# Stacking the fp16 query and key parts through a DRAM spill buffer, with fewer, larger DMAs

A Trainium2 kernel in raw Bass, reviewed for correctness before it was run.

## The reference

~~~python
import numpy as np
import jax
import jax.numpy as jnp
def _softmax(x, axis=-1):
    return jax.nn.softmax(x, axis=axis)
def _gelu(x):
    return jax.nn.gelu(x, approximate=True)
def _silu(x):
    return jax.nn.silu(x)
def _sigmoid(x):
    return jax.nn.sigmoid(x)
def _layernorm(x, axis=-1, eps=1e-05):
    m = jnp.mean(x, axis=axis, keepdims=True)
    v = jnp.var(x, axis=axis, keepdims=True)
    return (x - m) / jnp.sqrt(v + eps)
def _scatter_add(tgt, idx, src, axis=0):
    return tgt.at[idx].add(src)
def _segment_sum(src, seg, n):
    return jax.ops.segment_sum(src, seg, n)
kernel_name = 'mk_adj_seq_d4_adj_r2_ac4776'
def setup_inputs(seed: int=0):
    np.random.seed(seed)
    _w = jnp.asarray
    def _rec_inputs():
        import jax
        import jax.numpy as jnp
        _gk = jax.random.key(seed)
        x = -0.0005207 + 1.001 * jax.random.normal(jax.random.fold_in(_gk, 1), (8, 1024, 256), jnp.float32)
        _a = jax.random.bernoulli(jax.random.fold_in(_gk, 2), 0.00390625, (8, 1024, 1024))
        _a = jnp.logical_or(_a, jnp.swapaxes(_a, -1, -2))
        _a = jnp.logical_or(_a, jnp.eye(1024, dtype=bool))
        _af = _a.astype(jnp.float32)
        _af = _af * jax.random.uniform(jax.random.fold_in(_gk, 3), (8, 1024, 1024), jnp.float32, 0.05, 1)
        adj = _af
        return (x, adj)
    x, adj = _rec_inputs()
    def _L0_gnn_setup():
        import jax, jax.numpy as jnp
        import numpy as np
        NUM_HEADS = 8
        EPS = 1e-09
        key = jax.random.key(seed)
        ks = jax.random.split(key, 8)
        B, N, D = (2, 1024, 256)
        s = 1.0 / np.sqrt(D)
        x = jax.random.normal(ks[0], (B, N, D), dtype=jnp.float32)
        adjacency = jax.random.uniform(ks[1], (B, N, N), dtype=jnp.float32)
        W_q = jax.random.normal(ks[2], (D, D), dtype=jnp.float32) * s
        W_k = jax.random.normal(ks[3], (D, D), dtype=jnp.float32) * s
        W_v = jax.random.normal(ks[4], (D, D), dtype=jnp.float32) * s
        b_q = jnp.zeros((D,), jnp.float32)
        b_k = jnp.zeros((D,), jnp.float32)
        b_v = jnp.zeros((D,), jnp.float32)
        w_g = jax.random.normal(ks[5], (2 * D,), dtype=jnp.float32) * (1.0 / np.sqrt(2 * D))
        b_g = jnp.zeros((), jnp.float32)
        return {'x': x, 'adjacency': adjacency, 'W_q': W_q, 'b_q': b_q, 'W_k': W_k, 'b_k': b_k, 'W_v': W_v, 'b_v': b_v, 'w_g': w_g, 'b_g': b_g}
    _L0_gnn_all = _L0_gnn_setup()
    _L0_gnn_in = {k: v for k, v in _L0_gnn_all.items() if k in ('W_q', 'b_q', 'W_k', 'b_k', 'W_v', 'b_v', 'w_g', 'b_g')}
    del _L0_gnn_all
    def _L1_gnn_setup():
        import jax, jax.numpy as jnp
        import numpy as np
        BS, N, H = (8, 1024, 256)
        NEG_INF = -1000000000.0
        LEAKY_SLOPE = 0.01
        key = jax.random.key(seed)
        ks = jax.random.split(key, 8)
        feats = jax.random.normal(ks[0], (BS, N, H), dtype=jnp.float32)
        adj = jax.random.randint(ks[1], (BS, N, N), 0, 2).astype(jnp.float32)
        adj = jnp.maximum(adj, jnp.eye(N, dtype=jnp.float32)[None])
        s = 1.0 / np.sqrt(H)
        return {'feats': feats, 'adj_mat': adj, 'fc_w': jax.random.normal(ks[2], (H, H), dtype=jnp.float32) * s, 'fc_b': jax.random.normal(ks[3], (H,), dtype=jnp.float32) * s, 'q_w': jax.random.normal(ks[4], (1, H), dtype=jnp.float32) * s, 'q_b': jax.random.normal(ks[5], (1,), dtype=jnp.float32) * s, 'k_w': jax.random.normal(ks[6], (1, H), dtype=jnp.float32) * s, 'k_b': jax.random.normal(ks[7], (1,), dtype=jnp.float32) * s}
    _L1_gnn_all = _L1_gnn_setup()
    _L1_gnn_in = {k: v for k, v in _L1_gnn_all.items() if k in ('fc_w', 'fc_b', 'q_w', 'q_b', 'k_w', 'k_b')}
    del _L1_gnn_all
    def _L2_gnn_setup():
        import jax, jax.numpy as jnp
        import numpy as np
        import math
        D_MODEL = 256
        NHEAD = 8
        HEAD_DIM = D_MODEL // NHEAD
        LN_EPS = 1e-05
        def _layernorm(x, g, b):
            mu = jnp.mean(x, axis=-1, keepdims=True)
            var = jnp.mean(jnp.square(x - mu), axis=-1, keepdims=True)
            return (x - mu) * jax.lax.rsqrt(var + LN_EPS) * g + b
        key = jax.random.key(seed)
        ks = jax.random.split(key, 12)
        B, N, D = (4, 1024, D_MODEL)
        s = 1.0 / math.sqrt(D)
        inp = {'hidden': jax.random.normal(ks[0], (B, N, D), jnp.float32), 'adjacency': (jax.random.uniform(ks[1], (B, N, N)) > 0.98).astype(jnp.float32), 'Wq': jax.random.normal(ks[2], (D, D), jnp.float32) * s, 'bq': jnp.zeros((D,), jnp.float32), 'Wk': jax.random.normal(ks[3], (D, D), jnp.float32) * s, 'bk': jnp.zeros((D,), jnp.float32), 'Wv': jax.random.normal(ks[4], (D, D), jnp.float32) * s, 'bv': jnp.zeros((D,), jnp.float32), 'Wo': jax.random.normal(ks[5], (D, D), jnp.float32) * s, 'bo': jnp.zeros((D,), jnp.float32), 'g1': jnp.ones((D,), jnp.float32), 'b1': jnp.zeros((D,), jnp.float32), 'g2': jnp.ones((D,), jnp.float32), 'b2': jnp.zeros((D,), jnp.float32), 'Wf1': jax.random.normal(ks[6], (D, 4 * D), jnp.float32) * s, 'bf1': jnp.zeros((4 * D,), jnp.float32), 'Wf2': jax.random.normal(ks[7], (4 * D, D), jnp.float32) * (1.0 / math.sqrt(4 * D)), 'bf2': jnp.zeros((D,), jnp.float32)}
        return inp
    _L2_gnn_all = _L2_gnn_setup()
    _L2_gnn_in = {k: v for k, v in _L2_gnn_all.items() if k in ('Wq', 'bq', 'Wk', 'bk', 'Wv', 'bv', 'Wo', 'bo', 'g1', 'b1', 'g2', 'b2', 'Wf1', 'bf1', 'Wf2', 'bf2')}
    del _L2_gnn_all
    def _L3_gnn_setup():
        import jax, jax.numpy as jnp
        import numpy as np
        B, N, D, H = (8, 512, 256, 8)
        DK = D // H
        LN_EPS = 1e-05
        ADJ_MIN = 1e-08
        def _layer_norm(x, gamma, beta):
            mu = jnp.mean(x, axis=-1, keepdims=True)
            var = jnp.mean(jnp.square(x - mu), axis=-1, keepdims=True)
            return (x - mu) * jax.lax.rsqrt(var + LN_EPS) * gamma + beta
        key = jax.random.key(seed)
        ks = jax.random.split(key, 12)
        x = jax.random.normal(ks[0], (B, N, D), dtype=jnp.float32)
        adj = jax.random.uniform(ks[1], (B, N, N), dtype=jnp.float32)
        adj = adj / jnp.sum(adj, axis=-1, keepdims=True)
        s = 1.0 / np.sqrt(D)
        Wq = jax.random.normal(ks[2], (D, D), dtype=jnp.float32) * s
        bq = jnp.zeros((D,), dtype=jnp.float32)
        Wk = jax.random.normal(ks[3], (D, D), dtype=jnp.float32) * s
        bk = jnp.zeros((D,), dtype=jnp.float32)
        Wv = jax.random.normal(ks[4], (D, D), dtype=jnp.float32) * s
        bv = jnp.zeros((D,), dtype=jnp.float32)
        Wo = jax.random.normal(ks[5], (D, D), dtype=jnp.float32) * s
        bo = jnp.zeros((D,), dtype=jnp.float32)
        gamma = jnp.ones((D,), dtype=jnp.float32)
        beta = jnp.zeros((D,), dtype=jnp.float32)
        return {'x': x, 'adj': adj, 'Wq': Wq, 'bq': bq, 'Wk': Wk, 'bk': bk, 'Wv': Wv, 'bv': bv, 'Wo': Wo, 'bo': bo, 'gamma': gamma, 'beta': beta}
    _L3_gnn_all = _L3_gnn_setup()
    _L3_gnn_in = {k: v for k, v in _L3_gnn_all.items() if k in ('Wq', 'bq', 'Wk', 'bk', 'Wv', 'bv', 'Wo', 'bo', 'gamma', 'beta')}
    del _L3_gnn_all
    return {'x': x, 'adj': adj, 'L0_gnn_W_q': _L0_gnn_in['W_q'], 'L0_gnn_b_q': _L0_gnn_in['b_q'], 'L0_gnn_W_k': _L0_gnn_in['W_k'], 'L0_gnn_b_k': _L0_gnn_in['b_k'], 'L0_gnn_W_v': _L0_gnn_in['W_v'], 'L0_gnn_b_v': _L0_gnn_in['b_v'], 'L0_gnn_w_g': _L0_gnn_in['w_g'], 'L0_gnn_b_g': _L0_gnn_in['b_g'], 'L1_gnn_fc_w': _L1_gnn_in['fc_w'], 'L1_gnn_fc_b': _L1_gnn_in['fc_b'], 'L1_gnn_q_w': _L1_gnn_in['q_w'], 'L1_gnn_q_b': _L1_gnn_in['q_b'], 'L1_gnn_k_w': _L1_gnn_in['k_w'], 'L1_gnn_k_b': _L1_gnn_in['k_b'], 'L2_gnn_Wq': _L2_gnn_in['Wq'], 'L2_gnn_bq': _L2_gnn_in['bq'], 'L2_gnn_Wk': _L2_gnn_in['Wk'], 'L2_gnn_bk': _L2_gnn_in['bk'], 'L2_gnn_Wv': _L2_gnn_in['Wv'], 'L2_gnn_bv': _L2_gnn_in['bv'], 'L2_gnn_Wo': _L2_gnn_in['Wo'], 'L2_gnn_bo': _L2_gnn_in['bo'], 'L2_gnn_g1': _L2_gnn_in['g1'], 'L2_gnn_b1': _L2_gnn_in['b1'], 'L2_gnn_g2': _L2_gnn_in['g2'], 'L2_gnn_b2': _L2_gnn_in['b2'], 'L2_gnn_Wf1': _L2_gnn_in['Wf1'], 'L2_gnn_bf1': _L2_gnn_in['bf1'], 'L2_gnn_Wf2': _L2_gnn_in['Wf2'], 'L2_gnn_bf2': _L2_gnn_in['bf2'], 'L3_gnn_Wq': _L3_gnn_in['Wq'], 'L3_gnn_bq': _L3_gnn_in['bq'], 'L3_gnn_Wk': _L3_gnn_in['Wk'], 'L3_gnn_bk': _L3_gnn_in['bk'], 'L3_gnn_Wv': _L3_gnn_in['Wv'], 'L3_gnn_bv': _L3_gnn_in['bv'], 'L3_gnn_Wo': _L3_gnn_in['Wo'], 'L3_gnn_bo': _L3_gnn_in['bo'], 'L3_gnn_gamma': _L3_gnn_in['gamma'], 'L3_gnn_beta': _L3_gnn_in['beta']}
def reference(x, adj, L0_gnn_W_q, L0_gnn_b_q, L0_gnn_W_k, L0_gnn_b_k, L0_gnn_W_v, L0_gnn_b_v, L0_gnn_w_g, L0_gnn_b_g, L1_gnn_fc_w, L1_gnn_fc_b, L1_gnn_q_w, L1_gnn_q_b, L1_gnn_k_w, L1_gnn_k_b, L2_gnn_Wq, L2_gnn_bq, L2_gnn_Wk, L2_gnn_bk, L2_gnn_Wv, L2_gnn_bv, L2_gnn_Wo, L2_gnn_bo, L2_gnn_g1, L2_gnn_b1, L2_gnn_g2, L2_gnn_b2, L2_gnn_Wf1, L2_gnn_bf1, L2_gnn_Wf2, L2_gnn_bf2, L3_gnn_Wq, L3_gnn_bq, L3_gnn_Wk, L3_gnn_bk, L3_gnn_Wv, L3_gnn_bv, L3_gnn_Wo, L3_gnn_bo, L3_gnn_gamma, L3_gnn_beta):
    import jax
    import jax.numpy as jnp
    def _L0_gnn_ref(x, adjacency, W_q, b_q, W_k, b_k, W_v, b_v, w_g, b_g):
        import jax, jax.numpy as jnp
        import numpy as np
        NUM_HEADS = 8
        EPS = 1e-09
        B, N, D = x.shape
        H = NUM_HEADS
        hd = D // H
        Q = (x @ W_q + b_q).reshape(B, N, H, hd)
        K = (x @ W_k + b_k).reshape(B, N, H, hd)
        V = (x @ W_v + b_v).reshape(B, N, H, hd)
        scores = jnp.einsum('bihd,bjhd->bhij', Q, K) / jnp.sqrt(jnp.float32(hd))
        a = x @ w_g[:D]
        c = x @ w_g[D:]
        soul_bias = a[:, :, None] + c[:, None, :] + b_g
        scores = scores + (soul_bias + jnp.log(adjacency + EPS))[:, None, :, :]
        attn = jax.nn.softmax(scores, axis=-1)
        out = jnp.einsum('bhij,bjhd->bihd', attn, V).reshape(B, N, D)
        return out + x
    def _L1_gnn_ref(feats, adj_mat, fc_w, fc_b, q_w, q_b, k_w, k_b):
        import jax, jax.numpy as jnp
        import numpy as np
        BS, N, H = (8, 1024, 256)
        NEG_INF = -1000000000.0
        LEAKY_SLOPE = 0.01
        feat_proj = jnp.einsum('bnh,oh->bno', feats, fc_w) + fc_b
        q = jnp.einsum('bnh,oh->bno', feat_proj, q_w) + q_b
        k = jnp.einsum('bnh,oh->bno', feat_proj, k_w) + k_b
        logits = q + jnp.swapaxes(k, 2, 1)
        masked = logits + (1.0 - adj_mat) * NEG_INF
        masked = jnp.where(masked >= 0, masked, LEAKY_SLOPE * masked)
        atten = jax.nn.softmax(masked, axis=-1)
        out = jnp.einsum('bnm,bmh->bnh', atten, feat_proj)
        return out + feats
    def _L2_gnn_ref(hidden, adjacency, Wq, bq, Wk, bk, Wv, bv, Wo, bo, g1, b1, g2, b2, Wf1, bf1, Wf2, bf2):
        import jax, jax.numpy as jnp
        import numpy as np
        import math
        D_MODEL = 256
        NHEAD = 8
        HEAD_DIM = D_MODEL // NHEAD
        LN_EPS = 1e-05
        def _layernorm(x, g, b):
            mu = jnp.mean(x, axis=-1, keepdims=True)
            var = jnp.mean(jnp.square(x - mu), axis=-1, keepdims=True)
            return (x - mu) * jax.lax.rsqrt(var + LN_EPS) * g + b
        B, N, D = hidden.shape
        H, Hd = (NHEAD, HEAD_DIM)
        normed = _layernorm(hidden, g1, b1)
        q = (normed @ Wq + bq).reshape(B, N, H, Hd).transpose(0, 2, 1, 3)
        k = (normed @ Wk + bk).reshape(B, N, H, Hd).transpose(0, 2, 1, 3)
        v = (normed @ Wv + bv).reshape(B, N, H, Hd).transpose(0, 2, 1, 3)
        logits = jnp.einsum('bhnd,bhmd->bhnm', q, k) / math.sqrt(Hd)
        adj = adjacency[:, None, :, :]
        logits = logits + (2.0 * adj - 1.0)
        weights = jax.nn.softmax(logits, axis=-1)
        weights = weights * (0.25 + 0.75 * adj)
        weights = weights / jnp.maximum(weights.sum(axis=-1, keepdims=True), 1e-06)
        attended = jnp.einsum('bhnm,bhmd->bhnd', weights, v)
        attended = attended.transpose(0, 2, 1, 3).reshape(B, N, D)
        hidden = hidden + attended @ Wo + bo
        h2 = _layernorm(hidden, g2, b2)
        ff = jax.nn.gelu(h2 @ Wf1 + bf1, approximate=False) @ Wf2 + bf2
        return hidden + ff
    def _L3_gnn_ref(x, adj, Wq, bq, Wk, bk, Wv, bv, Wo, bo, gamma, beta):
        import jax, jax.numpy as jnp
        import numpy as np
        B, N, D, H = (8, 512, 256, 8)
        DK = D // H
        LN_EPS = 1e-05
        ADJ_MIN = 1e-08
        def _layer_norm(x, gamma, beta):
            mu = jnp.mean(x, axis=-1, keepdims=True)
            var = jnp.mean(jnp.square(x - mu), axis=-1, keepdims=True)
            return (x - mu) * jax.lax.rsqrt(var + LN_EPS) * gamma + beta
        b, n, d = x.shape
        q = (x @ Wq.T + bq).reshape(b, n, H, DK).transpose(0, 2, 1, 3)
        k = (x @ Wk.T + bk).reshape(b, n, H, DK).transpose(0, 2, 1, 3)
        v = (x @ Wv.T + bv).reshape(b, n, H, DK).transpose(0, 2, 1, 3)
        logits = jnp.einsum('bhqd,bhkd->bhqk', q, k) / np.sqrt(DK)
        logits = logits + jnp.log(jnp.clip(adj, ADJ_MIN, None))[:, None, :, :]
        attn = jax.nn.softmax(logits, axis=-1)
        out = jnp.einsum('bhqk,bhkd->bhqd', attn, v)
        out = out.transpose(0, 2, 1, 3).reshape(b, n, d)
        out = out @ Wo.T + bo
        return _layer_norm(x + out, gamma, beta)
    x = _L0_gnn_ref(x, adj, L0_gnn_W_q, L0_gnn_b_q, L0_gnn_W_k, L0_gnn_b_k, L0_gnn_W_v, L0_gnn_b_v, L0_gnn_w_g, L0_gnn_b_g)
    x = _L1_gnn_ref(x, adj, L1_gnn_fc_w, L1_gnn_fc_b, L1_gnn_q_w, L1_gnn_q_b, L1_gnn_k_w, L1_gnn_k_b)
    x = _L2_gnn_ref(x, adj, L2_gnn_Wq, L2_gnn_bq, L2_gnn_Wk, L2_gnn_bk, L2_gnn_Wv, L2_gnn_bv, L2_gnn_Wo, L2_gnn_bo, L2_gnn_g1, L2_gnn_b1, L2_gnn_g2, L2_gnn_b2, L2_gnn_Wf1, L2_gnn_bf1, L2_gnn_Wf2, L2_gnn_bf2)
    x = _L3_gnn_ref(x, adj, L3_gnn_Wq, L3_gnn_bq, L3_gnn_Wk, L3_gnn_bk, L3_gnn_Wv, L3_gnn_bv, L3_gnn_Wo, L3_gnn_bo, L3_gnn_gamma, L3_gnn_beta)
    return x
_drawn_inputs = setup_inputs
def setup_inputs(seed=0):
    import zlib
    import numpy as np
    out = dict(_drawn_inputs(seed))
    spreads = {'L0_gnn_b_q': (0.0, 0.1),
     'L0_gnn_b_k': (0.0, 0.8),
     'L0_gnn_b_v': (0.0, 0.1),
     'L2_gnn_bq': (0.0, 0.691),
     'L2_gnn_bk': (0.0, 0.8),
     'L2_gnn_bv': (0.0, 0.1),
     'L2_gnn_bo': (0.0, 0.1),
     'L2_gnn_g1': (1.0, 0.2),
     'L2_gnn_b1': (0.0, 0.1),
     'L2_gnn_g2': (1.0, 0.2),
     'L2_gnn_b2': (0.0, 0.1),
     'L2_gnn_bf1': (0.0, 0.1),
     'L2_gnn_bf2': (0.0, 0.1),
     'L3_gnn_bq': (0.0, 0.1),
     'L3_gnn_bk': (0.0, 0.8),
     'L3_gnn_bv': (0.0, 0.1),
     'L3_gnn_bo': (0.0, 0.1),
     'L3_gnn_gamma': (1.0, 0.2),
     'L3_gnn_beta': (0.0, 0.1)}
    factors = {}
    for name, (base, spread) in spreads.items():
        noise = np.random.default_rng([zlib.crc32(name.encode()), seed]).standard_normal(out[name].shape)
        drawn = base * np.exp(spread * noise) if base else spread * noise
        out[name] = jnp.asarray(drawn.astype(out[name].dtype))
    for name, factor in factors.items():
        out[name] = (out[name] * factor).astype(out[name].dtype)
    return out
~~~

## The kernel before

This version passed the check below.

Parts that the change does not touch are left out, as marked.

~~~python
from contextlib import ExitStack
import concourse.bass as bass
from concourse import mybir
P = 128
B, N, D = 8, 1024, 256
H = 8
HD = D // H
F = 4 * D
NT = N // P
DC = D // P
FC = F // P
HG = 4
UNITS = H * NT
GROUPS = UNITS // 8
PAIRS = GROUPS // 2
HALF = 512
LAG = 3
PROBS = 4
SCALE = float(HD) ** -0.5
LN_EPS = 1e-5
LOG_EPS = 1e-9
ADJ_MIN = 1e-8
NEG_INF = -1e9
LEAK = 0.01
BIG = 3.0e38
ALU = mybir.AluOpType
ACT = mybir.ActivationFunctionType
F32 = mybir.dt.float32
F16 = mybir.dt.float16
STACK = [0, 2, 3]
LAST_STEP = 8 * (GROUPS - 1) + 22
# ... lines 32 to 94 left out
        ring.add(("ffn", "xT", i), "act")
    for i in range(2 * FC):
        ring.add(("ffn", "up", i), "act")
    for i in range(4):
        ring.add(("ffn", "down", i), "dve")
    projections(ring, 3)
    projections(ring, 0)
    return ring
COLS = {}
_at = 0
for _name, _n in (("bq0", DC), ("bk0", DC), ("bq1", DC), ("bk1", DC), ("bq2", DC), ("bk2", DC), ("g1", DC),
                  ("b1", DC), ("g2", DC), ("b2", DC), ("bf1", FC), ("fcb", DC), ("kw", DC), ("wgc", DC),
                  ("bg", 1), ("qb", 1), ("kb", 1), ("sbq0", DC), ("sbq1", DC), ("sbq2", DC),
                  ("log_eps", 1), ("minus_half", NT)):
    COLS[_name] = _at
    _at += _n
NCOLS = _at
def graph_layers(nc, t):
    ctx = ExitStack()
    def sb(name, shape, dt=F32):
        return ctx.enter_context(nc.sbuf_tensor(name, shape, dt))
    def sem(name):
        return ctx.enter_context(nc.semaphore(name))
    ident = sb("ident", [P, P])
    vec = sb("vec", [P, NCOLS])
    w_qkv = [sb(f"w_qkv{a}", [P, 3, DC, D]) for a in range(3)]
    w_o = [None] + [sb(f"w_o{a}", [P, DC, D]) for a in (1, 2)]
    w_fc = sb("w_fc", [P, DC, D])
    w_up = sb("w_up", [P, DC, F])
    w_down = sb("w_down", [P, FC, D])
    rows = sb("rows", [P, 11, D])
    R_BV, R_BO, R_BF2, R_GAMMA, R_BETA, R_WGA, R_FCB, R_QW = (0, 1, 2), (None, 3, 4), 5, 6, 7, 8, 9, 10
    wide = sb("wide", [P, 2, DC, P])
    x_sb = sb("x_sb", [P, NT, D])
    ring_adj = sb("ring_adj", [P, 4, N])
    pt = sb("pt", [P, 2, 8, NT, P])
    probs = sb("probs", [P, PROBS, N])
    q_cat = sb("q_cat", [P, H, N], F16)
    k_cat = sb("k_cat", [P, H, N], F16)
    v_sb = sb("v_sb", [P, NT, D])
    col_row = sb("col_row", [P, N])
    small = sb("small", [P, 256])
    o_turned = sb("o_turned", [P, 2 * P])
    o_nat = sb("o_nat", [P, 2, D])
    o_T = sb("o_T", [P, DC, 2 * P])
    flat = pt[:, :, :, :, :].rearrange("p a b c d -> p (a b c d)")
    xT = flat[:, 0:DC * N].rearrange("p (c n) -> p c n", c=DC)
    x_next = ring_adj[:, 0:2, :].rearrange("p s (t d) -> p (s t) d", d=D)
    normed = flat[:, 2048:4096].rearrange("p (t d) -> p t d", t=NT)
    qk_f32 = flat[:, 4096:6144].rearrange("p (i n) -> p i n", i=4)
    parts = flat[:, 6144:10240].bitcast(F16).rearrange("p (w s g n) -> p w s g n", w=2, s=2, g=2)
    products = flat[:, 2048:4096].rearrange("p (t d) -> p t d", t=NT)
    featT = flat[:, 10240:12288].rearrange("p (c n) -> p c n", c=DC)
    gat_pt = flat[:, 12288:14336].rearrange("p (b m n) -> p b m n", b=2, m=NT)
    act_up = flat[:, 8192:16384].rearrange("p (f n) -> p f n", f=FC)
    sums, gated = small[:, 0:64], small[:, 64:128]
    low, low2 = small[:, 128:136], small[:, 136:144]
    recip = small[:, 144:152]
    row_add = small[:, 152:160]
    stats = small[:, 160:208].rearrange("p (t s) -> p t s", t=NT)
    mean_var = small[:, 208:224].rearrange("p (t s) -> p t s", t=NT)
    var_eps, rstd = small[:, 224:232], small[:, 232:240]
    low_units = sb("low_units", [P, PROBS])
    bank_sc = ctx.enter_context(nc.psum_tensor("bank_sc", [P, 4, HALF], F32))
    bank_tr = ctx.enter_context(nc.psum_tensor("bank_tr", [P, 3, HALF], F32))
    bank_o = ctx.enter_context(nc.psum_tensor("bank_o", [P, 2 * P], F32))
    def col(name, c=0):
        return vec[:, COLS[name] + c:COLS[name] + c + 1]
    raw = flat.rearrange("p (w c n) -> p w c n", c=DC, n=D)
    turned = [(t["L1_gnn_fc_w"], w_fc[:, :, :]), (t["L3_gnn_Wq"], w_qkv[2][:, 0]), (t["L3_gnn_Wk"], w_qkv[2][:, 1]),
              (t["L3_gnn_Wv"], w_qkv[2][:, 2]), (t["L3_gnn_Wo"], w_o[2][:, :, :])]
    w_in, id_zero, id_ready, w_turned, w_copied, consts = (sem("w_in"), sem("id_zero"), sem("id_ready"),
                                                           sem("w_turned"), sem("w_copied"), sem("consts"))
    chunks = lambda ap: ap.rearrange("(c p) n -> p c n", p=P)
    columns = [("bq0", "L0_gnn_b_q"), ("bk0", "L0_gnn_b_k"), ("bq1", "L2_gnn_bq"), ("bk1", "L2_gnn_bk"),
               ("bq2", "L3_gnn_bq"), ("bk2", "L3_gnn_bk"), ("g1", "L2_gnn_g1"), ("b1", "L2_gnn_b1"),
               ("g2", "L2_gnn_g2"), ("b2", "L2_gnn_b2"), ("bf1", "L2_gnn_bf1"), ("fcb", "L1_gnn_fc_b")]
    on_rows = [(R_BV[0], "L0_gnn_b_v"), (R_BV[1], "L2_gnn_bv"), (R_BV[2], "L3_gnn_bv"), (R_BO[1], "L2_gnn_bo"),
               (R_BO[2], "L3_gnn_bo"), (R_BF2, "L2_gnn_bf2"), (R_GAMMA, "L3_gnn_gamma"), (R_BETA, "L3_gnn_beta"),
               (R_FCB, "L1_gnn_fc_b")]
    loads = [(raw[:, i], chunks(w)) for i, (w, _) in enumerate(turned)]
    loads += [(w_qkv[0][:, i], chunks(t["L0_gnn_W_" + n])) for i, n in enumerate("qkv")]
    loads += [(w_qkv[1][:, i], chunks(t["L2_gnn_W" + n])) for i, n in enumerate("qkv")]
    loads += [(w_o[1][:, :, :], chunks(t["L2_gnn_Wo"])), (w_up[:, :, :], chunks(t["L2_gnn_Wf1"])),
              (w_down[:, :, :], chunks(t["L2_gnn_Wf2"]))]
    for name, source in columns:
        n = t[source].shape[0] // P
        loads.append((vec[:, COLS[name]:COLS[name] + n], t[source].rearrange("(c p) -> p c", p=P)))
    loads.append((vec[:, COLS["kw"]:COLS["kw"] + DC], t["L1_gnn_k_w"].rearrange("a (c p) -> p (a c)", p=P)))
    loads.append((vec[:, COLS["wgc"]:COLS["wgc"] + DC], t["L0_gnn_w_g"][D:2 * D].rearrange("(c p) -> p c", p=P)))
    loads += [(rows[:, r], t[source].partition_broadcast(P)) for r, source in on_rows]
    loads += [(rows[:, R_WGA], t["L0_gnn_w_g"][0:D].partition_broadcast(P)),
              (rows[:, R_QW], t["L1_gnn_q_w"].rearrange("a d -> (a d)").partition_broadcast(P)),
              (col("bg"), t["L0_gnn_b_g"].partition_broadcast(P)), (col("qb"), t["L1_gnn_q_b"].partition_broadcast(P)),
              (col("kb"), t["L1_gnn_k_b"].partition_broadcast(P))]
    with nc.allow_non_contiguous_dma(reason="small vectors, once"), nc.Block() as block:
        @block.sync
        def _(sp):
            for dst, src in loads:
                sp.dma_start(dst, src).then_inc(w_in, 16)
            sp.wait_ge(w_in, 16 * len(loads))
        @block.gpsimd
        def _(pool):
            pool.memset(ident[:, :], 0.0).then_inc(id_zero, 1)
            pool.wait_ge(id_zero, 1)
            pool.affine_select(out=ident[:, :], in_=ident[:, :], compare_op=ALU.not_equal, fill=1.0, base=0,
                               pattern=[[-1, P]], channel_multiplier=1).then_inc(id_ready, 1)
        @block.tensor
        def _(pe):
            pe.wait_ge(id_ready, 1)
            pe.wait_ge(w_in, 16 * len(loads))
            for i in range(len(turned)):
                if i >= 4:
                    pe.wait_ge(w_copied, i - 3)
                for ci in range(DC):
                    for co in range(DC):
                        last = pe.transpose(bank_sc[:, i % 4, (ci * DC + co) * P:(ci * DC + co + 1) * P],
                                            raw[:, i, co, ci * P:(ci + 1) * P], ident[:, :])
                last.then_inc(w_turned, 1)
        @block.vector
        def _(dve):
            dve.wait_ge(w_in, 16 * len(loads))
            for a in range(3):
                dve.tensor_scalar(vec[:, COLS[f"sbq{a}"]:COLS[f"sbq{a}"] + DC],
                                  vec[:, COLS[f"bq{a}"]:COLS[f"bq{a}"] + DC], SCALE, None, ALU.mult).then_inc(consts, 1)
            dve.memset(col("log_eps"), LOG_EPS).then_inc(consts, 1)
            dve.memset(vec[:, COLS["minus_half"]:COLS["minus_half"] + NT], -0.5).then_inc(consts, 1)
            for w, name in enumerate(("wgc", "kw")):
                for c in range(DC):
                    dve.tensor_copy(wide[:, w, c], col(name, c).to_broadcast([P, P])).then_inc(consts, 1)
            for i, (_, dst) in enumerate(turned):
                dve.wait_ge(w_turned, i + 1)
                dve.tensor_copy(dst, bank_sc[:, i % 4, :].rearrange("p (c n) -> p c n", c=DC)).then_inc(w_copied, 1)
            dve.wait_ge(w_copied, len(turned))
            dve.wait_ge(consts, 9)
    turn, dense = turn_ring(), dense_ring()
    x_in, x_res_in = sem("x_in"), sem("x_res_in")
    adj_in = [sem(f"adj_in{i}") for i in range(4)]
    cat_in = [sem(f"cat_in{g}") for g in range(2)]
    y_out = sem("y_out")
    pe_dense, pe_scores, pe_turn, pe_pv = sem("pe_dense"), sem("pe_scores"), sem("pe_turn"), sem("pe_pv")
    dense_free = {"act": sem("dense_free_act"), "dve": sem("dense_free_dve")}
    turn_free = {"act": sem("turn_free_act"), "dve": sem("turn_free_dve")}
    v_low, v_gate, v_parts, v_x, v_rowadd, v_own = (sem("v_low"), sem("v_gate"), sem("v_parts"), sem("v_x"),
                                                    sem("v_rowadd"), sem("v_own"))
    v_stats, v_normed, v_leaky = sem("v_stats"), sem("v_normed"), sem("v_leaky")
    a_exp, a_ln, a_o, a_line = sem("a_exp"), sem("a_ln"), sem("a_o"), sem("a_line")
    p_clip, p_own, p_bias, p_rstd, p_y = sem("p_clip"), sem("p_own"), sem("p_bias"), sem("p_rstd"), sem("p_y")
    batch_sems = [x_in, x_res_in, *adj_in, *cat_in, y_out, pe_dense, pe_scores, pe_turn, pe_pv, *dense_free.values(),
                  *turn_free.values(), v_low, v_gate, v_parts, v_x, v_rowadd, v_own, v_stats, v_normed, v_leaky,
                  a_exp, a_ln, a_o, a_line, p_clip, p_own, p_bias, p_rstd, p_y]
    X_DONE = [GROUPS, GROUPS + NT, GROUPS + NT + PAIRS, GROUPS + NT + 2 * PAIRS, GROUPS + NT + 3 * PAIRS]
    exps_before = [0, UNITS + NT, 2 * UNITS + NT]
    v_low_before = exps_before
    pvs_before = [0, GROUPS + NT, 2 * GROUPS + NT]
    def unit(u):
        p, g, n, j = u // 16, u // 8 % 2, u // 4 % 2, u % 4
        return p, g, n, HG * g + j, 2 * p + n
    def turned_by(a, group, owner):
        return max(turn.nth[turn.index[(a, "P", u, i)]] for u in range(8 * group, 8 * group + 8) for i in range(2)
                   if turn.owner[turn.index[(a, "P", u, i)]] == owner)
    class Stage:
        def __init__(self, ring, parts, stacks, rowadd, adj, ln, own, bias):
            self.ring, self.parts, self.stacks, self.rowadd = ring, parts, stacks, rowadd
            self.adj, self.ln, self.own, self.bias = adj, ln, own, bias
    before_loop = Stage(first_ring(), parts=0, stacks=0, rowadd=0, adj=0, ln=0, own=0, bias=0)
    in_loop = Stage(dense, parts=16, stacks=2, rowadd=1, adj=4 * NT // 4 - 1, ln=NT - 2 + NT, own=NT - 2,
                    bias=3 * NT - 2)
    def sp_load_adj(sp, item, i):
        sp.dma_start(ring_adj[:, i % 4, :], t["adj"][item, (i % NT) * P:(i % NT + 1) * P, :].rearrange(
            "o p m -> p (o m)")).then_inc(adj_in[i % 4], 16)
    def x_of(item):
        return t["x"][item].rearrange("o (t p) d -> p (o t) d", p=P)
    def sp_stack_parts(sp, parts_before):
        for g in range(2):
            for w, (cat, order) in enumerate(((q_cat, (0, 0, 1, 1)), (k_cat, (0, 1, 0, 1)))):
                sp.wait_ge(v_parts, parts_before + 4 * g + 2 * w + 2)
                for j in range(HG):
                    for r, part in enumerate(order):
                        sp.dma_start(cat[32 * r:32 * r + 32, HG * g + j, :], parts[32 * j:32 * j + 32, w, part, g, :]
                                     ).then_inc(cat_in[g], 16)
    STACK_DMAS = 32
    def sp_layer0(sp, item, st):
        sp_load_adj(sp, item, 2)
        sp_load_adj(sp, item, 3)
        sp.wait_ge(pe_dense, st.ring.filled((0, "xT", 3)))
        sp.wait_ge(v_rowadd, st.rowadd + 1)
        sp_load_adj(sp, item, 0)
        sp_load_adj(sp, item, 1)
        sp_stack_parts(sp, st.parts)
    def sp_layer0_end(sp, st):
        for i in range(4):
            sp.wait_ge(adj_in[i], 16 * (st.adj + 1))
        for g in range(2):
            sp.wait_ge(cat_in[g], 16 * STACK_DMAS * (st.stacks + 1))
        sp.wait_ge(x_res_in, 16)
    def pool_soul_bias(pool, n, ln, own):
        tile = ring_adj[:, n % 4, :]
        pool.wait_ge(a_ln, ln)
        pool.tensor_tensor(tile, tile, col_row[:, :], ALU.add).then_inc(p_own, 1)
        pool.wait_ge(p_own, own)
        pool.tensor_scalar(tile, tile, row_add[:, n:n + 1], None, ALU.add).then_inc(p_bias, 1)
    def pool_layer0(pool, st):
        pool.wait_ge(dense_free["act"], st.ring.nth[st.ring.index[(0, "c", 1)]])
        pool.wait_ge(v_rowadd, st.rowadd + 1)
        for n in range(2):
            pool_soul_bias(pool, n, st.ln + n + 1, st.own + n + 1)
    def pe_bank(pe, ring, key):
        ring.wait_free(pe, key, dense_free)
        return bank_sc[:, ring.bank(key), :]
    def pe_turn_x(pe, ring, layer, src, ready=None):
        for i in range(4):
            if ready is not None:
                ready(i // 2)
            out = pe_bank(pe, ring, (layer, "xT", i))
            for q in range(4):
                last = pe.transpose(out[:, q * P:(q + 1) * P],
                                    src[:, 4 * (i // 2) + q, (i % 2) * P:(i % 2 + 1) * P], ident[:, :])
            last.then_inc(pe_dense, 1)
    def pe_xT_there(pe, ring, layer, halves=(0, 1)):
        for h in halves:
            for i in (2 * h, 2 * h + 1):
                k = ring.index[(layer, "xT", i)]
                pe.wait_ge(dense_free[ring.owner[k]], ring.nth[k])
    def pe_product(pe, ring, key, lhs, rhs, chunks=DC):
        out = pe_bank(pe, ring, key)
        for c in range(chunks):
            last = pe.matmul(out, lhs(c), rhs(c), start=(c == 0), stop=(c == chunks - 1))
        last.then_inc(pe_dense, 1)
    def pe_rows_product(pe, ring, key, lhs, rhs, chunks=DC):
        out = pe_bank(pe, ring, key)
        for n in range(2):
            for c in range(chunks):
                last = pe.matmul(out[:, n * D:(n + 1) * D], lhs(n, c), rhs(c), start=(c == 0), stop=(c == chunks - 1))
        last.then_inc(pe_dense, 1)
    def pe_project(pe, ring, a):
        layer, w = STACK[a], w_qkv[a]
# ... lines 332 to 338 left out
    def pe_layer0_start(pe, st):
        pe.wait_ge(x_in, 16)
        pe_turn_x(pe, st.ring, 0, x_next)
        pe_xT_there(pe, st.ring, 0)
# ... lines 343 to 345 left out
    def act_evacuate(act, ring, key, dst, func=ACT.Copy, **kw):
        act.wait_ge(pe_dense, ring.filled(key))
        act.activation(dst, bank_sc[:, ring.bank(key), :], func, **kw).then_inc(dense_free["act"], 1)
    def act_take_xT(act, ring, layer, gain=None, shift=None):
        for i in range(4):
            if ring.owner[ring.index[(layer, "xT", i)]] == "act":
# ... lines 352 to 355 left out
                else:
                    act_evacuate(act, ring, (layer, "xT", i), dst, ACT.Identity, bias=col(shift, c), scale=col(gain, c))
    def act_take_qk(act, ring, a, parts_before):
        for i in range(8):
            g, m = i // 4, i // 2 % 2
            if i >= 4:
                act.wait_ge(v_parts, parts_before + i - 3)
            bias = col(f"bk{a}", g) if m else col(f"sbq{a}", g)
            act_evacuate(act, ring, (STACK[a], "qk", i), qk_f32[:, i % 4, :], ACT.Identity, bias=bias,
# ... lines 365 to 369 left out
    def act_layer0_end(act, st):
        act_take_qk(act, st.ring, 0, st.parts)
        for n in range(2):
            act.wait_ge(adj_in[n], 16 * (st.adj + 1))
            act.activation(ring_adj[:, n, :], ring_adj[:, n, :], ACT.Ln, bias=col("log_eps")).then_inc(a_ln, 1)
    class Own:
# ... lines 376 to 385 left out
    def dve_take_xT(dve, ring, layer):
        for i in range(4):
            if ring.owner[ring.index[(layer, "xT", i)]] == "dve":
                h, c = i // 2, i % 2
                dve.wait_ge(pe_dense, ring.filled((layer, "xT", i)))
                dve.tensor_copy(xT[:, c, h * HALF:(h + 1) * HALF], bank_sc[:, ring.bank((layer, "xT", i)), :]
                                ).then_inc(dense_free["dve"], 1)
    def dve_row_sums(dve, own, src, r, add):
        for n in range(NT):
# ... lines 395 to 398 left out
    def dve_split_qk(dve, own, ring, a):
        for i in range(8):
            g, m, h = i // 4, i // 2 % 2, i % 2
            dve.wait_ge(dense_free["act"], ring.nth[ring.index[(STACK[a], "qk", i)]])
            hi, lo = (parts[:, m, s, g, h * HALF:(h + 1) * HALF] for s in range(2))
            own.link(dve.tensor_copy(hi, qk_f32[:, i % 4, :]))
            dve.tensor_tensor(lo, qk_f32[:, i % 4, :], hi, ALU.subtract).then_inc(v_parts, 1)
    def dve_take_rows(dve, ring, key, i, r):
        dve.wait_ge(pe_dense, ring.filled(key))
        dve.tensor_tensor(v_sb[:, 2 * i:2 * i + 2, :],
                          bank_sc[:, ring.bank(key), :].rearrange("p (n d) -> p n d", n=2),
                          rows[:, r:r + 1, :].to_broadcast([P, 2, D]), ALU.add).then_inc(dense_free["dve"], 1)
    def dve_layer0_start(dve, own, st):
        dve_take_xT(dve, st.ring, 0)
        dve.wait_ge(x_in, 16)
        dve_row_sums(dve, own, x_next, R_WGA, col("bg"))
    def dve_layer0_end(dve, own, st):
# ... lines 416 to 418 left out
    with nc.Block() as block:
        @block.sync
        def _(sp):
            sp.dma_start(x_next, x_of(slice(0, 1))).then_inc(x_in, 16)
            sp.dma_start(x_sb[:, :, :], x_of(slice(0, 1))).then_inc(x_res_in, 16)
            sp_layer0(sp, slice(0, 1), before_loop)
            sp_layer0_end(sp, before_loop)
# ... lines 426 to 447 left out
    with nc.Fori(0, B) as b:
        next_item = bass.ds((b + 1) % B, 1)
        with nc.Block() as block:
            @block.sync
            def _(sp):
# ... lines 453 to 466 left out
                sp.wait_ge(v_low, 2 * UNITS + NT + 48)
                sp.dma_start(x_next, x_of(next_item)).then_inc(x_in, 16)
                sp.wait_ge(v_low, 3 * UNITS + NT)
                sp_layer0(sp, next_item, in_loop)
                sp.wait_ge(v_normed, 3 * NT)
                sp.dma_start(x_sb[:, :, :], x_of(next_item)).then_inc(x_res_in, 16)
                sp.wait_ge(p_y, NT)
                sp.dma_start(t["out"][bass.ds(b, 1)].rearrange("o (t p) d -> p (o t) d", p=P), normed
                             ).then_inc(y_out, 16)
                sp_layer0_end(sp, in_loop)
                sp.wait_ge(y_out, 16)
            @block.gpsimd
            def _(pool):
                def clip(i):
                    tile = ring_adj[:, i % 4, :]
                    pool.wait_ge(adj_in[i % 4], 16 * (i // 4))
                    pool.tensor_scalar(tile, tile, ADJ_MIN, None, ALU.max).then_inc(p_clip, 1)
                def bias(i):
                    tile = ring_adj[:, i % 4, :]
                    if i < NT:
                        pool_soul_bias(pool, i, i - 1, i - 1)
                        return
                    pool.wait_ge(adj_in[i % 4], 16 * (i // 4))
                    if i < 2 * NT:
                        pool.tensor_scalar(tile, tile, 1.0, -NEG_INF, ALU.subtract, ALU.mult).then_inc(p_bias, 1)
# ... lines 492 to 516 left out
            def _(pe):
                def scores(a, u):
                    p, g, n, h, tile = unit(u)
                    if a and u % 8 == 0 and u < 16:
                        pe.wait_ge(cat_in[g], 16 * STACK_DMAS * a)
                    if a and u == 0:
                        k = dense.index[(STACK[a], "qk", 7)]
                        pe.wait_ge(dense_free["act"], dense.nth[k])
                        pe.wait_ge(dense_free["dve"], dense.nth[dense.index[(STACK[a], "v", 3)]])
                    if u >= 2:
                        pe.wait_ge(v_low, v_low_before[a] + u - 1)
                    for h2 in range(2):
                        last = pe.matmul(bank_sc[:, 2 * (u % 2) + h2, :], q_cat[:, h, tile * P:(tile + 1) * P],
                                         k_cat[:, h, h2 * HALF:(h2 + 1) * HALF], start=True, stop=True)
                    last.then_inc(pe_scores, 1)
                def turn_probs(key, src, slot):
                    for i in range(2):
                        turn.wait_free(pe, (*key, i), turn_free)
                        for q in range(4):
                            last = pe.transpose(bank_tr[:, turn.bank((*key, i)), q * P:(q + 1) * P],
                                                src[:, (4 * i + q) * P:(4 * i + q + 1) * P], ident[:, :])
                        last.then_inc(pe_turn, 1)
                def attention(a, meanwhile=None):
                    for s in range(LAST_STEP + 1):
# ... lines 541 to 551 left out
                        if 0 <= group < GROUPS:
# ... lines 553 to 566 left out
                            if NT - 1 in tiles:
                                last.then_inc(pe_pv, 1)
                        if s == LAST_STEP - 4 and meanwhile:
                            meanwhile()
                        if s >= 20 and (s - 20) % 8 == 0:
# ... lines 572 to 575 left out
                            for n in range(2):
                                last = pe.transpose(bank_tr[:, turn.bank(key), n * P:(n + 1) * P],
                                                    o_turned[:, n * P:(n + 1) * P], ident[:, :])
                            last.then_inc(pe_turn, 1)
                        if a and s >= 29 and (s - 29) % 16 == 0:
                            pair = (s - 29) // 16
# ... lines 582 to 585 left out
                            for c in range(DC):
                                for n in range(2):
                                    last = pe.transpose(bank_tr[:, turn.bank(key), (2 * c + n) * P:(2 * c + n + 1) * P],
                                                        o_nat[:, n, c * P:(c + 1) * P], ident[:, :])
                            last.then_inc(pe_turn, 1)
                        if a and s >= 30 and (s - 30) % 16 == 0:
                            pair = (s - 30) // 16
# ... lines 593 to 595 left out
                            for n in range(2):
                                for c in range(DC):
                                    last = pe.matmul(bank_tr[:, turn.bank(key), n * D:(n + 1) * D],
                                                     o_T[:, c, n * P:(n + 1) * P], w_o[a][:, c, :],
                                                     start=(c == 0), stop=(c == DC - 1))
                            last.then_inc(pe_turn, 1)
                attention(0)
                pe.wait_ge(v_x, X_DONE[0])
# ... lines 604 to 608 left out
                for i in range(4):
                    c, h = i // 2, i % 2
                    pe_product(pe, dense, (1, "featT", i), lambda k: w_fc[:, k, c * P:(c + 1) * P],
                               lambda k: xT[:, k, h * HALF:(h + 1) * HALF])
                pe.wait_ge(dense_free["act"], dense.nth[dense.index[(1, "featT", 3)]])
                for i in range(2):
                    pe_product(pe, dense, (1, "k", i), lambda c: wide[:, 1, c, :],
                               lambda c: featT[:, c, i * HALF:(i + 1) * HALF])
                for s in range(NT + 1):
# ... lines 618 to 621 left out
                    if n >= 0:
# ... lines 623 to 625 left out
                        if n == 0:
                            pe.wait_ge(dense_free["dve"], dense.nth[dense.index[(1, "feat", 3)]])
                            pe.wait_ge(dense_free["act"], dense.nth[dense.index[(1, "k", 1)]])
                        if n >= 4:
                            pe.wait_ge(v_x, X_DONE[0] + n - 3)
                        for m in range(NT):
                            last = pe.matmul(bank_sc[:, n % 4, 0:D], gat_pt[:, n % 2, m, :], v_sb[:, m, :],
                                             start=(m == 0), stop=(m == NT - 1))
                        last.then_inc(pe_pv, 1)
                pe_turn_x(pe, dense, 2, normed, lambda h: pe.wait_ge(v_normed, 4 * (h + 1)))
                pe_xT_there(pe, dense, 2)
# ... lines 637 to 640 left out
                for i in range(2 * FC):
                    f, h = i // 2, i % 2
                    pe_product(pe, dense, ("ffn", "up", i), lambda c: w_up[:, c, f * P:(f + 1) * P],
                               lambda c: xT[:, c, h * HALF:(h + 1) * HALF])
                pe.wait_ge(dense_free["act"], dense.nth[dense.index[("ffn", "up", 2 * FC - 1)]])
                for i in range(4):
                    pe_rows_product(pe, dense, ("ffn", "down", i),
# ... lines 648 to 655 left out
            def _(act):
                def log(i):
                    tile = ring_adj[:, i % 4, :]
                    if i < NT:
                        if i >= 4:
                            act.wait_ge(adj_in[i % 4], 16 * (i // 4))
                        act.activation(tile, tile, ACT.Ln, bias=col("log_eps")).then_inc(a_ln, 1)
                    else:
                        act.wait_ge(p_clip, i - 3 * NT + 1)
                        act.activation(tile, tile, ACT.Ln).then_inc(a_ln, 1)
                def take_turned(key, dst):
                    act.wait_ge(pe_turn, turn.filled(key))
                    act.activation(dst, bank_tr[:, turn.bank(key), :], ACT.Copy).then_inc(turn_free["act"], 1)
                def attention(a, meanwhile=None):
                    first = STACK[a] * NT
                    for s in range(LAST_STEP + 1):
                        u = s - LAG
                        if 0 <= u < UNITS:
                            group = u // 8
                            if u % 8 == 0 and group >= 2:
                                act.wait_ge(pe_pv, pvs_before[a] + group - 1)
                            for i in range(2 if a == 1 else 1):
                                take_turned((a, "P", u, i), pt[:, group % 2, u % 8, 4 * i:4 * i + 4, :])
# ... lines 679 to 685 left out
                        if s >= 18 and (s - 18) % 8 == 0 and s < 8 * GROUPS + 18:
                            group = (s - 18) // 8
                            act.wait_ge(pe_pv, pvs_before[a] + group + 1)
                            if group >= 1:
                                act.wait_ge(pe_turn, turn.filled((a, "O", group - 1)))
                            act.activation(o_turned[:, :], bank_o[:, :], ACT.Copy).then_inc(a_o, 1)
                        if s == LAST_STEP - 4 and meanwhile:
                            meanwhile()
                        if a and s >= 29 and (s - 29) % 16 == 0:
                            pair = (s - 29) // 16
                            if pair >= 1:
                                act.wait_ge(pe_turn, turn.filled((a, "W", pair - 1)))
                            take_turned((a, "T", pair), o_T[:, :, :].rearrange("p c n -> p (c n)"))
                act.preload_act_table_set("natural_log_exp_and_others")
# ... lines 700 to 708 left out
                act.wait_ge(v_rowadd, 1)
                act.wait_ge(dense_free["act"], dense.nth[dense.index[(1, "k", 1)]])
                for s in range(NT + 2):
                    if s < NT:
                        if s >= PROBS:
                            act.wait_ge(pe_turn, turn.filled(("gat", s - PROBS, 1)))
                        act.activation(probs[:, s % PROBS, :], col_row[:, :], ACT.Identity,
                                       bias=row_add[:, s:s + 1]).then_inc(a_line, 1)
# ... lines 717 to 722 left out
                    if n >= 0:
                        if n >= 2:
                            act.wait_ge(pe_pv, GROUPS + n - 1)
                        take_turned(("gat", n, 0), gat_pt[:, n % 2, 0:4, :])
                act_take_xT(act, dense, 2, "g1", "b1")
# ... lines 728 to 742 left out
            def _(dve):
                own = Own(dve)
                link = own.link
                def biased(a, u):
                    p, g, n, h, tile = unit(u)
                    dve.wait_ge(pe_scores, a * UNITS + u + 1)
                    if g == 0 and u % 16 in (0, 4):
                        i = STACK[a] * NT + tile
# ... lines 751 to 754 left out
                    if u >= PROBS:
                        dve.wait_ge(pe_turn, turn.filled((a, "P", u - PROBS, 1)))
                    dve.tensor_tensor_reduce(probs[:, u % PROBS, :], bank_sc[:, 2 * (u % 2):2 * (u % 2) + 2, :],
                                             ring_adj[:, tile % 4, :], -1.0, BIG, ALU.add, ALU.min,
# ... lines 759 to 765 left out
                def finish(a, group):
# ... lines 767 to 778 left out
                    key = (a, "O", group)
                    dve.wait_ge(pe_turn, turn.filled(key))
                    ins = dve.tensor_tensor(
                        o_nat[:, :, g * P:(g + 1) * P].rearrange("p n (j d) -> p n j d", j=HG),
# ... lines 783 to 789 left out
                def project_out(a, pair):
# ... lines 791 to 794 left out
                    link(dve.tensor_tensor(xs, xs, rows[:, R_BO[a]:R_BO[a] + 1, :].to_broadcast([P, 2, D]), ALU.add))
                    dve.wait_ge(pe_turn, turn.filled(key))
                    dve.tensor_tensor(xs, xs, bank_tr[:, turn.bank(key), :].rearrange("p (n d) -> p n d", n=2),
                                      ALU.add).then_inc(turn_free["dve"], 1)
                    dve.wait_ge(turn_free["dve"], turn.nth[turn.index[key]])
                    dve.sem_inc(v_x, 1)
                def take_turned(key, dst):
                    dve.wait_ge(pe_turn, turn.filled(key))
                    dve.tensor_copy(dst, bank_tr[:, turn.bank(key), :].rearrange("p (m n) -> p m n", n=P)
                                    ).then_inc(turn_free["dve"], 1)
                def attention(a, meanwhile=None):
                    for s in range(LAST_STEP + 1):
# ... lines 807 to 811 left out
                        if a != 1 and 0 <= u < UNITS:
                            group = u // 8
                            if u % 8 == 0 and group >= 2:
                                dve.wait_ge(pe_pv, pvs_before[a] + group - 1)
                            take_turned((a, "P", u, 1), pt[:, group % 2, u % 8, 4:8, :])
                        if s == LAST_STEP - 4 and meanwhile:
# ... lines 818 to 840 left out
                for i in range(4):
                    dve_take_rows(dve, dense, (1, "feat", i), i, R_FCB)
                dve.wait_ge(dense_free["dve"], dense.nth[dense.index[(1, "feat", 3)]])
                dve_row_sums(dve, own, v_sb, R_QW, col("qb"))
                for s in range(NT + 5):
# ... lines 846 to 857 left out
                    if 0 <= n < NT:
                        if n >= 2:
                            dve.wait_ge(pe_pv, GROUPS + n - 1)
                        take_turned(("gat", n, 1), gat_pt[:, n % 2, 4:8, :])
                    n = s - 4
                    if 0 <= n < NT:
                        dve.wait_ge(a_exp, UNITS + n + 1)
                        link(dve.reciprocal(recip[:, n:n + 1], sums[:, n:n + 1]))
                        dve.wait_ge(pe_pv, GROUPS + n + 1)
                        dve.scalar_tensor_tensor(out=x_sb[:, n, :], in0=bank_sc[:, n % 4, 0:D],
                                                 scalar=recip[:, n:n + 1], in1=x_sb[:, n, :], op0=ALU.mult,
# ... lines 869 to 878 left out
                for i in range(4):
                    xs = x_sb[:, 2 * i:2 * i + 2, :]
                    link(dve.tensor_tensor(xs, xs, rows[:, R_BF2:R_BF2 + 1, :].to_broadcast([P, 2, D]), ALU.add))
                    dve.wait_ge(pe_dense, dense.filled(("ffn", "down", i)))
                    dve.tensor_tensor(xs, xs, bank_sc[:, dense.bank(("ffn", "down", i)), :].rearrange(
                        "p (n d) -> p n d", n=2), ALU.add).then_inc(dense_free["dve"], 1)
# ... lines 885 to 895 left out
INPUTS = ["x", "adj", "L0_gnn_W_q", "L0_gnn_b_q", "L0_gnn_W_k", "L0_gnn_b_k", "L0_gnn_W_v", "L0_gnn_b_v",
# ... lines 897 to 901 left out
def kernel(**inputs):
# ... lines 903 to 907 left out
    for name in INPUTS:
# ... lines 909 to 912 left out
        tensors[name] = nc.dram_tensor(f"in_{name}", a.shape, mybir.dt.from_np(a.dtype), kind="ExternalInput").ap()
    tensors["out"] = nc.dram_tensor("out_0", (B, N, D), F32, kind="ExternalOutput").ap()
# ... lines 915 to 917 left out
~~~

## The change

The stacked operands `q_cat` and `k_cat` need the four 32-partition head blocks of `parts` moved onto the same 32 partitions, which took 32 small SBUF-to-SBUF DMAs per head group. This version writes each half of `parts` once to an internal DRAM tensor `spill`, then reads it back with the head index as a free dimension, so one DMA fills all four heads of a 32-row block. That is two writes and eight reads per group. A new semaphore `parts_out` makes each read-back follow its spill write, and `STACK_DMAS` falls from 32 to 8.

~~~diff
--- before.py
+++ after.py
@@ -136,8 +136,9 @@
     small = sb("small", [P, 256])
     o_turned = sb("o_turned", [P, 2 * P])
     o_nat = sb("o_nat", [P, 2, D])
     o_T = sb("o_T", [P, DC, 2 * P])
+    spill = nc.dram_tensor("spill", (2, 2, 2, P, N), F16, kind="Internal").ap()
     flat = pt[:, :, :, :, :].rearrange("p a b c d -> p (a b c d)")
     xT = flat[:, 0:DC * N].rearrange("p (c n) -> p c n", c=DC)
     x_next = ring_adj[:, 0:2, :].rearrange("p s (t d) -> p (s t) d", d=D)
     normed = flat[:, 2048:4096].rearrange("p (t d) -> p t d", t=NT)
@@ -227,8 +228,9 @@
                 dve.tensor_copy(dst, bank_sc[:, i % 4, :].rearrange("p (c n) -> p c n", c=DC)).then_inc(w_copied, 1)
             dve.wait_ge(w_copied, len(turned))
             dve.wait_ge(consts, 9)
     turn, dense = turn_ring(), dense_ring()
+    parts_out = sem("parts_out")
     x_in, x_res_in = sem("x_in"), sem("x_res_in")
     adj_in = [sem(f"adj_in{i}") for i in range(4)]
     cat_in = [sem(f"cat_in{g}") for g in range(2)]
     y_out = sem("y_out")
@@ -239,9 +241,9 @@
                                                     sem("v_rowadd"), sem("v_own"))
     v_stats, v_normed, v_leaky = sem("v_stats"), sem("v_normed"), sem("v_leaky")
     a_exp, a_ln, a_o, a_line = sem("a_exp"), sem("a_ln"), sem("a_o"), sem("a_line")
     p_clip, p_own, p_bias, p_rstd, p_y = sem("p_clip"), sem("p_own"), sem("p_bias"), sem("p_rstd"), sem("p_y")
-    batch_sems = [x_in, x_res_in, *adj_in, *cat_in, y_out, pe_dense, pe_scores, pe_turn, pe_pv, *dense_free.values(),
+    batch_sems = [parts_out, x_in, x_res_in, *adj_in, *cat_in, y_out, pe_dense, pe_scores, pe_turn, pe_pv, *dense_free.values(),
                   *turn_free.values(), v_low, v_gate, v_parts, v_x, v_rowadd, v_own, v_stats, v_normed, v_leaky,
                   a_exp, a_ln, a_o, a_line, p_clip, p_own, p_bias, p_rstd, p_y]
     X_DONE = [GROUPS, GROUPS + NT, GROUPS + NT + PAIRS, GROUPS + NT + 2 * PAIRS, GROUPS + NT + 3 * PAIRS]
     exps_before = [0, UNITS + NT, 2 * UNITS + NT]
@@ -266,15 +268,17 @@
     def x_of(item):
         return t["x"][item].rearrange("o (t p) d -> p (o t) d", p=P)
     def sp_stack_parts(sp, parts_before):
         for g in range(2):
+            for w in range(2):
+                sp.wait_ge(v_parts, parts_before + 4 * g + 2 * w + 2)
+                sp.dma_start(spill[w, g].rearrange("s p n -> p s n"), parts[:, w, :, g, :]).then_inc(parts_out, 16)
             for w, (cat, order) in enumerate(((q_cat, (0, 0, 1, 1)), (k_cat, (0, 1, 0, 1)))):
-                sp.wait_ge(v_parts, parts_before + 4 * g + 2 * w + 2)
-                for j in range(HG):
-                    for r, part in enumerate(order):
-                        sp.dma_start(cat[32 * r:32 * r + 32, HG * g + j, :], parts[32 * j:32 * j + 32, w, part, g, :]
-                                     ).then_inc(cat_in[g], 16)
-    STACK_DMAS = 32
+                sp.wait_ge(parts_out, 16 * (parts_before // 2 + 2 * g + w + 1))
+                for r, part in enumerate(order):
+                    sp.dma_start(cat[32 * r:32 * r + 32, HG * g:HG * g + HG, :],
+                                 spill[w, g, part].rearrange("(j d) n -> d j n", j=HG)).then_inc(cat_in[g], 16)
+    STACK_DMAS = 8
     def sp_layer0(sp, item, st):
         sp_load_adj(sp, item, 2)
         sp_load_adj(sp, item, 3)
         sp.wait_ge(pe_dense, st.ring.filled((0, "xT", 3)))
~~~

## The check

The check is the build for the chip, then a run in the instruction-level simulator with its race detector on. The run must end, and the outputs must be finite and agree with the reference within bounds. The ways it can end:

A. it passes
B. a data race: two accesses to the same memory (SBUF, PSUM or DRAM) that nothing orders, a PSUM bank conflict among them
C. a semaphore race: a wait that different increments can meet, or an increment or clear that is not ordered with a wait and can change what the wait sees
D. deadlock or hang: instructions wait on each other for ever, whether the build finds the cycle, the simulator stops, or the run times out
E. NaN or inf turns up in an output or on the way
F. wrong values: finite, but they differ from the reference by more than the check allows
G. a read of memory that was never written or still holds another tile's data, or an access out of bounds
H. the build refuses the kernel: no space, an operand or instruction that the hardware rules do not allow, or a check of the builder such as low-precision accumulation
I. the chip stops the program with an error

## The review, before the run

**`parts_out` (least trust).** SP is its only waiter, and every increment comes from a spill-write DMA. Within one `g`, the first loop issues two DMAs with no wait on `parts_out` between them: `sp.dma_start(spill[w, g].rearrange("s p n -> p s n"), parts[:, w, :, g, :]).then_inc(parts_out, 16)` for w = 0, then w = 1. The second loop then waits `16 * (parts_before // 2 + 2 * g + w + 1)`.

With `parts_before = 0, g = 0` the values are:
- Both writes may be in flight, and together they bring the semaphore to 32.
- The w = 0 wait asks for 16.
- The w = 0 write, the w = 1 write, or a mixture of their per-engine increments can supply that 16.

For g = 1 the same happens at 48, with two writes outstanding above a settled 32. It recurs in every stack, before the loop and in each trip.

The `v_parts` wait between the two writes orders the second issue after DVE's work. It does not order it after the first DMA's completion. Issuing both on SP does not help either: the Trainium skill's "DMA: Bandwidth & Descriptors" says completion is not FIFO per issuing engine, and that two DMAs in flight on one semaphore can pass a wait early. The w = 0 read-back of `spill[0, g, part]` could therefore start before that write has landed. The w = 1 waits (32, 64) ask for everything issued so far and are sound.

The other DMA semaphores shown avoid this pattern. `adj_in` has one semaphore per slot, `cat_in` one per group, and `w_in` is awaited only at its total.

**`parts_out` totals.** One stack adds 4 × 16. `v_parts` adds 8 per stack, so `parts_before // 2` gives 0, 4, 8 for bases 0, 8, 16, which is consistent. The semaphore joins `batch_sems`, and the last wait of each stack covers all of its increments. No increment is outstanding when the batch semaphores are cleared.

**`cat_in`.** There are 2 × 4 DMAs per `g`, and `STACK_DMAS = 8` matches. PE waits `16 * STACK_DMAS * a`, and `sp_layer0_end` waits `16 * STACK_DMAS * (st.stacks + 1)`. Both are totals.

**`spill` reuse.** The next stack's writes follow `v_parts` increments that come after the previous attention. In that attention PE waited on `cat_in[g]` at u = 0 and u = 8. For layer 0, SP itself waits on `cat_in` in `sp_layer0_end`. Safe.

**`parts` reuse.** `parts` covers flat columns 6144–10239, and unit 6 of `pt` is the first to overwrite it. PE waits on `cat_in[1]` at u = 8, before turning unit 6 at step 9. The w = 1 read-backs of g = 1 are issued only after all four spill writes completed, so `cat_in[1]` also covers the reads of `parts`. Safe.

**`q_cat`/`k_cat` overwrite.** The `v_parts` waits and `sp.wait_ge(v_low, 3 * UNITS + NT)` remain, and the writes only move later. Safe.

**Deadlock.** DVE and ACT produce `v_parts` without needing SP's stack DMAs. The order i = 0..7 gives w = 0 at count 2 and w = 1 at count 4 in each group. No cycle.

**Shapes and layout.**
- `spill[w, g]` is [2, P, N], viewed as [P, 2, N]. The source is [P, 2, N] fp16.
- The read-back `(j d) n -> d j n` is [32, 4, 1024], and so is `cat[32 * r:32 * r + 32, HG * g:HG * g + HG, :]`.
- Element (d, j, n) is `parts[32 * j + d, w, part, g, n]`, as before.
- There is no cast, the last dimension is contiguous, and partitions come from dim 0.

**Numerics and uninitialised reads.** The data are the same fp16 values. Every spill element is written before it is read if the ordering holds.

**Build.** One internal DRAM tensor of 2 MiB and one more semaphore are cheap.

The wait for the w = 0 half is the only suspicion that no line closes. A detector working from declared ordering should report it as an ambiguous wait, before or instead of a data race on `spill`.

Chances: A 15, B 12, C 66, D 2, E 1, F 1, G 1, H 2, I 0.
Forecast: C

## The result

The version failed with a semaphore race.

~~~text
SemaphoreRace: SP (I-182) waits for semaphore $106 parts_out >= 16, which can be met by SP (I-178) (incremented it to 16) and also by SP (I-180) (incremented it to 32): on hardware the wait may pass after either.
~~~

## The repair

A later version passed the same check. Against the failing version:

~~~diff
--- before.py
+++ after.py
@@ -223,32 +223,32 @@
             for w, name in enumerate(("wgc", "kw")):
                 for c in range(DC):
                     dve.tensor_copy(wide[:, w, c], col(name, c).to_broadcast([P, P])).then_inc(consts, 1)
             for i, (_, dst) in enumerate(turned):
                 dve.wait_ge(w_turned, i + 1)
                 dve.tensor_copy(dst, bank_sc[:, i % 4, :].rearrange("p (c n) -> p c n", c=DC)).then_inc(w_copied, 1)
             dve.wait_ge(w_copied, len(turned))
             dve.wait_ge(consts, 9)
     turn, dense = turn_ring(), dense_ring()
-    parts_out = sem("parts_out")
+    parts_out = [sem("q_parts_out"), sem("k_parts_out")]
     x_in, x_res_in = sem("x_in"), sem("x_res_in")
     adj_in = [sem(f"adj_in{i}") for i in range(4)]
     cat_in = [sem(f"cat_in{g}") for g in range(2)]
     y_out = sem("y_out")
     pe_dense, pe_scores, pe_turn, pe_pv = sem("pe_dense"), sem("pe_scores"), sem("pe_turn"), sem("pe_pv")
     dense_free = {"act": sem("dense_free_act"), "dve": sem("dense_free_dve")}
     turn_free = {"act": sem("turn_free_act"), "dve": sem("turn_free_dve")}
     v_low, v_gate, v_parts, v_x, v_rowadd, v_own = (sem("v_low"), sem("v_gate"), sem("v_parts"), sem("v_x"),
                                                     sem("v_rowadd"), sem("v_own"))
     v_stats, v_normed, v_leaky = sem("v_stats"), sem("v_normed"), sem("v_leaky")
     a_exp, a_ln, a_o, a_line = sem("a_exp"), sem("a_ln"), sem("a_o"), sem("a_line")
     p_clip, p_own, p_bias, p_rstd, p_y = sem("p_clip"), sem("p_own"), sem("p_bias"), sem("p_rstd"), sem("p_y")
-    batch_sems = [parts_out, x_in, x_res_in, *adj_in, *cat_in, y_out, pe_dense, pe_scores, pe_turn, pe_pv, *dense_free.values(),
+    batch_sems = [*parts_out, x_in, x_res_in, *adj_in, *cat_in, y_out, pe_dense, pe_scores, pe_turn, pe_pv, *dense_free.values(),
                   *turn_free.values(), v_low, v_gate, v_parts, v_x, v_rowadd, v_own, v_stats, v_normed, v_leaky,
                   a_exp, a_ln, a_o, a_line, p_clip, p_own, p_bias, p_rstd, p_y]
     X_DONE = [GROUPS, GROUPS + NT, GROUPS + NT + PAIRS, GROUPS + NT + 2 * PAIRS, GROUPS + NT + 3 * PAIRS]
     exps_before = [0, UNITS + NT, 2 * UNITS + NT]
     v_low_before = exps_before
     pvs_before = [0, GROUPS + NT, 2 * GROUPS + NT]
     def unit(u):
         p, g, n, j = u // 16, u // 8 % 2, u // 4 % 2, u % 4
         return p, g, n, HG * g + j, 2 * p + n
@@ -265,21 +265,21 @@
     def sp_load_adj(sp, item, i):
         sp.dma_start(ring_adj[:, i % 4, :], t["adj"][item, (i % NT) * P:(i % NT + 1) * P, :].rearrange(
             "o p m -> p (o m)")).then_inc(adj_in[i % 4], 16)
     def x_of(item):
         return t["x"][item].rearrange("o (t p) d -> p (o t) d", p=P)
     def sp_stack_parts(sp, parts_before):
         for g in range(2):
             for w in range(2):
                 sp.wait_ge(v_parts, parts_before + 4 * g + 2 * w + 2)
-                sp.dma_start(spill[w, g].rearrange("s p n -> p s n"), parts[:, w, :, g, :]).then_inc(parts_out, 16)
+                sp.dma_start(spill[w, g].rearrange("s p n -> p s n"), parts[:, w, :, g, :]).then_inc(parts_out[w], 16)
             for w, (cat, order) in enumerate(((q_cat, (0, 0, 1, 1)), (k_cat, (0, 1, 0, 1)))):
-                sp.wait_ge(parts_out, 16 * (parts_before // 2 + 2 * g + w + 1))
+                sp.wait_ge(parts_out[w], 16 * (parts_before // 4 + g + 1))
                 for r, part in enumerate(order):
                     sp.dma_start(cat[32 * r:32 * r + 32, HG * g:HG * g + HG, :],
                                  spill[w, g, part].rearrange("(j d) n -> d j n", j=HG)).then_inc(cat_in[g], 16)
     STACK_DMAS = 8
     def sp_layer0(sp, item, st):
         sp_load_adj(sp, item, 2)
         sp_load_adj(sp, item, 3)
         sp.wait_ge(pe_dense, st.ring.filled((0, "xT", 3)))
         sp.wait_ge(v_rowadd, st.rowadd + 1)
~~~

## Why

**The lines that cause it.** In `sp_stack_parts`, the first inner loop issues two spill writes for a given `g`. Both end in `.then_inc(parts_out, 16)`, and SP never waits on `parts_out` between them. The second inner loop then waits with `sp.wait_ge(parts_out, 16 * (parts_before // 2 + 2 * g + w + 1))`.

**The arithmetic behind the message.** A wait value of 16 needs `parts_before // 2 + 2 * g + w` to be 0. With bases that are multiples of 8, that means `parts_before = 0`, `g = 0`, `w = 0`. The stage `before_loop` is built with `parts=0`, so its stack contains such a wait. Whether a call inside the loop also passes 0 is in lines left out above.

The order of events on SP is:
1. SP waits for the w = 0 parts and starts the write of `spill[0, 0]`. The tool shows an increment to 16.
2. SP waits on `v_parts` for the w = 1 parts and starts the write of `spill[1, 0]`. The tool shows an increment to 32.
3. SP waits for `parts_out >= 16`, which is meant to say that the write in step 1 has landed.

Both writes are outstanding on one semaphore, and nothing orders their completions. Either can supply the 16, which is what the tool states: "can be met by SP (I-178) (incremented it to 16) and also by SP (I-180) (incremented it to 32)".

The `v_parts` wait between the two writes says that DVE has finished more parts. It says nothing about the first DMA.

The w = 1 wait asks for 32, the total issued so far, so only both writes together can meet it. At g = 1 with base 0, the w = 0 wait asks for 48 with two writes outstanding above a settled 32, so it has the same ambiguity. The output holds one report and does not show that one.

**The repair.** `parts_out = [sem("q_parts_out"), sem("k_parts_out")]` with `.then_inc(parts_out[w], 16)` gives the q write and the k write a counter each. Each semaphore now gets one write per `g`, so two per stack. Since `v_parts` grows by 8 per stack, the base becomes `parts_before // 4`. The waits `16 * (parts_before // 4 + g + 1)` are:
- base 0: 16 and 32
- base 8: 48 and 64
- base 16: 80 and 96

When the g = 1 write on a semaphore is issued, SP has already passed the g = 0 wait on that same semaphore. At most one increment is therefore outstanding per semaphore, and each wait can be met by one DMA only.

This cures the fault rather than silencing the check, because the w = 0 read-back now depends on the w = 0 write itself. It also keeps the w = 1 write free to overlap the w = 0 read-backs.

`*parts_out` in `batch_sems` follows from the list and keeps both semaphores among the batch ones. The new names play no part. The spill layout, the read-back pattern and `STACK_DMAS = 8` are unchanged, and the later version passed with them, so they were not at fault.

A repair on one semaphore could wait for the total of both writes before any read-back. It would give up the overlap (not run).

**Not settled.** The output does not show whether a data race on `spill` would have been reported next, or how far the outputs would have been off.

## On a chip

Yes, it could do harm: the Trainium skill's "DMA: Bandwidth & Descriptors" says that a later DMA's per-engine completions can fill an earlier one's count on a shared semaphore, and records stale reads from this on trn2. Here `q_cat` could be filled from bytes of `spill` that the w = 0 write had not yet replaced, giving wrong scores without an error. How often this would happen is not shown, since the second write also waits for later `v_parts` increments, which may leave the first time to land.

## The review in hindsight

The forecast and the cause were both right. The deciding step was to list what was outstanding on `parts_out` at each wait: two writes, together 32, against a wait for 16.

The review then asked whether the intervening `v_parts` wait or the shared issuing engine ordered the two completions, and closed neither in the kernel's favour. It also separated the sound waits for the total (32, 64) from the unsound ones (16, 48), and the repair's per-write semaphores answer exactly that distinction.

The findings it called safe, on `cat_in` counts, `spill` reuse, shapes and layout, fit the later version, which passed with those lines unchanged but for the `parts_out` semaphore. The tool's first report was the ambiguous wait, as the review expected, and not a data race on `spill`.

## What to carry to other kernels

When a change adds a DMA round trip, list for every wait on its semaphore which DMAs may still be outstanding on it. A threshold below the total issued cannot tell those DMAs apart: a later one's increments may meet it, unless the earlier ones were known to have landed before the later one was issued. A wait on some other semaphore between two DMAs, or issuing both from one engine, does not by itself order their completions. Give each DMA that may be in flight its own semaphore, or wait for the total of all that may have been issued on it, and recompute the base count when the semaphore is split.
